# Token embedding, attention and a routed mixture-of-experts layer

A Trainium2 kernel in raw Bass, and a series of changes to it. Each change is traced through the code, then its result is given.

The kernel embeds 16 sequences of 128 tokens, runs attention over them in four chunks of four, routes each token to four experts, and sums the expert outputs onto `h`. Each engine has its own program in one block, and named semaphores taken through `s(...)` carry the order between engines and, for the most part, between dependent instructions of one engine. In the expert phase, rounds of `RING` = 8 tiles run: for each tile, Sync loads 128 dispatched rows into `x_t`, TensorE transposes them (`tile_in`) and multiplies by W1 (`tile_up`) and W2 (`tile_down`), and GPSIMD scatters the results to `y_rows`. ScalarE copies W1 and the biases, and VectorE copies W2, of each tile's expert into one of two `w_now` slots, two tiles ahead of use. Each of these two engines applies bias and ReLU to one half of the hidden units, and ScalarE scales the outputs into `y_t`.

## The inputs

The reference program's inputs, by name, type and shape:

~~~text
x: int32 [16, 128]
L0_tok_token_table: float32 [15, 128]
L0_tok_pos_table: float32 [1024, 128]
L0_tok_row_table: float32 [30, 64]
L0_tok_col_table: float32 [30, 64]
L0_tok_w_spatial: float32 [128, 128]
L0_tok_ln_gamma: float32 [128]
L0_tok_ln_beta: float32 [128]
L0_attn_W_q: float32 [128, 128]
L0_attn_W_k: float32 [128, 128]
L0_attn_W_v: float32 [128, 128]
L0_attn_W_o: float32 [128, 128]
L0_attn_ln_gamma: float32 [128]
L0_attn_ln_beta: float32 [128]
L0_ffn_g1: float32 [128, 8]
L0_ffn_g2: float32 [8, 128, 8]
L0_ffn_W1: float32 [8, 8, 128, 256]
L0_ffn_b1: float32 [8, 8, 256]
L0_ffn_W2: float32 [8, 8, 256, 128]
L0_ffn_b2: float32 [8, 8, 128]
~~~

## The kernel

This version passes the check below. Parts that the changes do not touch are left out, as marked.

~~~python
from contextlib import ExitStack
import numpy as np
import concourse.bass as bass
from concourse import mybir
F32 = mybir.dt.float32
BF16 = mybir.dt.bfloat16
I32 = mybir.dt.int32
U32 = mybir.dt.uint32
ALU = mybir.AluOpType
ACT = mybir.ActivationFunctionType
AX_X = mybir.AxisListType.X
PAD, BOS, EOS, ROW, SEP = 10, 11, 12, 13, 14
LAST_COLOR = 9
LN_EPS = 1e-5
NOT_A_GRID = 64.0
RSQRT_MAGIC = 1597463007.0
BELOW_ALL = -3.0e38
def tower_kernel(nc, x, token_table, pos_table, row_table, col_table, w_spatial, tok_gamma, tok_beta,
                 W_q, W_k, W_v, W_o, attn_gamma, attn_beta, g1, g2, W1, b1, W2, b2, out):
    B, T = x.shape
    D = token_table.shape[1]
    VOCAB = token_table.shape[0]
    MAX_H = row_table.shape[0]
    MAX_W = col_table.shape[0]
    HALF = D // 2
    H = 8
    HD = D // H
    HG = 32
    G = g1.shape[1]
    E = g2.shape[2]
    NE = G * E
    NR = 1 + G
    FF = W1.shape[3]
    FC = FF // 128
    P = 128
    N = B * T
    CH = 4
    NCH = B // CH
    PICKS = 4
    REGION = N + P
    ROWLEN = D + 4
    NT = NE + (N * PICKS - NE) // P
    RING = 8
    NT = -(-NT // RING) * RING
    assert T == P and D == P and FC == 2
    x_rows = nc.dram_tensor("dispatched_rows", [NE * REGION + P, ROWLEN], F32, kind="Internal").ap()
    y_rows = nc.dram_tensor("expert_outputs", [N * PICKS, D], F32, kind="Internal").ap()
    with ExitStack() as ctx:
        def sb(name, shape, dt=F32):
            return ctx.enter_context(nc.sbuf_tensor(name, shape, dt))
        def psum(name):
            return ctx.enter_context(nc.psum_tensor(name, [P, 512], F32))
        def sem(name):
            return ctx.enter_context(nc.semaphore(name))
        def area(name, words):
            whole = sb(name, [P, words])
            used = [0]
            def take(shape, dt=F32):
                n = int(np.prod(shape[1:])) * mybir.dt.size(dt) // 4
                lo = used[0]
                used[0] += n
                assert used[0] <= words, (name, used[0])
                v = whole[0:shape[0], lo:lo + n]
                if dt != F32:
                    v = v.bitcast(dt)
                dims = " ".join(f"d{i}" for i in range(len(shape) - 1))
                return v.rearrange(f"p ({dims}) -> p {dims}", **{f"d{i}": d for i, d in enumerate(shape[1:-1])})
            def again():
                used[0] = 0
# ... lines 70 to 89 left out
        EW = FF + FC + FC * D
        experts = sb("experts", [P, NE, EW])
        h = sb("h", [P, B, D])
        xa_mean = sb("xa_mean", [P, B])
# ... lines 94 to 106 left out
        rc_T = take([P, 96])
        b1_raw = take([NE, FF])
        table = take([96, D])
        ids = take([96, T], I32)
# ... lines 111 to 113 left out
        codes = take([96, T], BF16)
        codes_by_seq = take([96, B, T], BF16)
        onehot = take([96, B, T])
        again()
        xa = take([P, CH, D])
        xaT = take([P, 2, P])
        qT = take([P, 2, P])
        k_heads = take([P, 2, H, P])
        v_heads = take([P, 2, H, HG])
        neg_max = take([P, 2, H])
        row_sum = take([P, 2, H])
        row_inv = take([P, 2, H])
        probs = take([P, 2, H, P])
        probsT = take([P, H, P])
        cT_heads = take([P, 2, P])
        cx = take([P, 2, D])
        cxT = take([P, 2, P])
        again()
        w_now = take([P, 2, EW])
        x_t = take([P, RING, ROWLEN])
        xT_t = take([P, 2, P])
        hT_t = take([P, 2, FC, P])
        y_t = take([P, RING, D])
        combT = take([NE, 512])
        tile_cnt = take([P, NE])
        tile_cnt_i = take([P, NE], I32)
        tile_end = take([P, NE])
        tile_le = take([P, NE])
        tile_lc = take([P, NE])
        picked_n = take([P, NE])
        tile_tab = take([P, 4])
        tab_e = take([1, P], I32)
        tab_r = take([1, P], I32)
        pad_at = take([1, NE], I32)
        y_in = experts[:].rearrange("p e w -> p (e w)")[:, 0:N * PICKS].rearrange("p (c n) -> p c n", c=NCH)
        y = sb("y", [P, CH, D])
        yn = sb("yn", [P, CH, D])
# ... lines 151 to 173 left out
        S = [psum("S0"), psum("S1")]
        PT = [psum("PT0"), psum("PT1")]
        M0, M1, M2, M3 = psum("M0"), psum("M1"), psum("M2"), psum("M3")
        spread_bank, emb_bank = (S[0], S[1], PT[0], PT[1]), (M0, M1, M2, M3)
        x_bank, h_bank, y_bank = S, (PT, (M0, M1)), (M2, M3)
        names = {}
        def s(name):
            if name not in names:
                names[name] = sem(name)
            return names[name]
        def at(t, b):
            return t[:, b] if isinstance(b, int) else t[:, bass.ds(b, 1)].squeeze(1)
        def some(t, b, n):
            return t[:, b:b + n] if isinstance(b, int) else t[:, bass.ds(b, n)]
        def ge(eng, name, n):
            if not (isinstance(n, int) and n <= 0):
                eng.wait_ge(s(name), n)
        def rounds(eng, n, body):
            body(0)
            with eng.Fori(1, n) as it:
                body(it)
        class Steps:
            def __init__(self, eng, name, per):
                self.eng, self.sem, self.per, self.k, self.round = eng, s(name), per, 0, 0
            def start(self, r):
                assert self.k in (0, self.per), (self.k, self.per)
                self.k, self.round = 0, r
            def did(self, ins):
                ins.then_inc(self.sem, 1)
                self.k += 1
            def ready(self):
                self.eng.wait_ge(self.sem, self.round * self.per + self.k)
            def then(self, ins):
                self.did(ins)
                self.ready()
        W_SP, W_Q, W_K, W_V, W_O = range(5)
        def across(ap):
            return ap.partition_broadcast(P)
        block = ctx.enter_context(nc.Block())
        @block.sync
        def _(sp):
            sp.wait_ge(s("ids_zero"), 1)
            for k in range(3):
                sp.dma_start(ids[32 * k:32 * k + B, :], x).then_inc(s("ids_in"), 16)
            for i, w in enumerate((w_spatial, W_q, W_k, W_v, W_o)):
                sp.dma_start(w_raw[:, i, :], w).then_inc(s("w_in"), 16)
# ... lines 220 to 231 left out
            for g in range(G):
                sp.dma_start(experts[:, g * E:(g + 1) * E, 0:FF], W1[g].rearrange("e d f -> d e f")
                             ).then_inc(s("experts_in"), 16)
                sp.dma_start(experts[:, g * E:(g + 1) * E, FF + FC:EW],
                             W2[g].rearrange("e (p c) d -> p e (c d)", c=FC)).then_inc(s("experts_in"), 16)
            sp.wait_ge(s("pad_rows_ready"), 1)
            sp.dma_start(x_rows[NE * REGION:NE * REGION + P, :], pad_rows[:]).then_inc(s("padded"), 16)
            regs = [sp.alloc_register(f"row{r}") for r in range(RING)]
            def pad(it):
                lo = slice(it * RING, it * RING + RING) if isinstance(it, int) else bass.ds(it * RING, RING)
                sp.load(regs, pad_at[0:1, lo])
                for r in range(RING):
                    row = sp.snap(regs[r], min_val=0, max_val=NE * REGION - P)
                    sp.dma_start(x_rows[bass.ds(row, P), :], pad_rows[:]).then_inc(s("padded"), 16)
            def rows_in(it):
                lo = slice(it * RING, it * RING + RING) if isinstance(it, int) else bass.ds(it * RING, RING)
                sp.load(regs, tab_r[0:1, lo])
                for r in range(RING):
                    row = sp.snap(regs[r], min_val=0, max_val=NE * REGION)
                    ge(sp, f"y_stored{r}", it * 16)
                    sp.dma_start(x_t[:, r, :], x_rows[bass.ds(row, P), :]).then_inc(s(f"tile_loaded{r}"), 16)
            PADS = NE // RING
            sp.wait_ge(s("table_ready"), 3)
            pad(0)
            sp.wait_ge(s("padded"), 16 * (1 + RING))
# ... lines 257 to 266 left out
            for r in range(RING):
                sp.wait_ge(s(f"y_stored{r}"), 16 * (NT // RING))
            for c in range(NCH):
                sp.dma_start(y_in[:, c, :].rearrange("p (q n) -> p q n", q=CH),
# ... lines 271 to 273 left out
        def _(pool):
# ... lines 275 to 328 left out
            with pool.Fori(0, NCH) as c:
                pool.wait_ge(s("payload_ready"), chunk_rows)
                pool.reg_add(chunk_rows, chunk_rows, CH + 4)
                for q in range(CH):
                    for j in range(PICKS):
                        nc.gpsimd.indirect_dma_start(
                            x_rows, bass.IndirectOffsetOnAxis(ap=pick_row[:, q, j:j + 1], axis=0),
                            payload[:, q, j, :], None).then_inc(s("dispatched"), 16)
            out_tiles = [pool.alloc_register(f"out_tiles{k}") for k in range(2)]
            last_row = pool.to_reg(N * PICKS - 1)
            for k in range(2):
                pool.reg_mov(out_tiles[k], 1)
            with pool.Fori(0, NT // RING) as it:
                for r in range(RING):
                    pool.wait_ge(s(f"y_tile{r % 2}"), out_tiles[r % 2])
                    pool.reg_add(out_tiles[r % 2], out_tiles[r % 2], 1)
                    nc.gpsimd.indirect_dma_start(
                        y_rows, bass.IndirectOffsetOnAxis(ap=x_t[:, r, D:D + 1].bitcast(U32), axis=0),
                        y_t[:, r, :], None, bounds_check=last_row, oob_is_err=False
                    ).then_inc(s(f"y_stored{r}"), 16)
        @block.tensor
        def _(pe):
# ... lines 351 to 371 left out
            pe.wait_ge(s("w_T"), 5)
            pe.wait_ge(s("b1T"), FC)
            for c in range(NCH):
                pe.wait_ge(s("onehot"), c + 1)
# ... lines 376 to 378 left out
            def x_transpose(b, j):
                pe.wait_ge(s("xa"), b + 1)
                nc.tensor.transpose(M0[:, 0:128], xa[:, j, :], ident[:]).then_inc(s("xaT_ps"), 1)
            def qkv(b, j):
                pe.wait_ge(s("xaT"), b + 1)
                ge(pe, "k_heads", 2 * b)
                nc.tensor.matmul(M2[:, 0:128], w_T[:, W_K, :], xaT[:, j % 2, :], start=True, stop=True
                                 ).then_inc(s("k_ps"), 1)
                ge(pe, "v_heads", b)
                nc.tensor.matmul(M1[:, 0:128], w_T[:, W_Q, :], xaT[:, j % 2, :], start=True, stop=True)
                nc.tensor.matmul(M1[:, 128:256], xaT[:, j % 2, :], w_T[:, W_V, :], start=True, stop=True
                                 ).then_inc(s("qv_ps"), 1)
            def scores(b, j):
                pe.wait_ge(s("qT"), b + 1)
                for k in range(2):
                    pe.wait_ge(s("k_heads"), 2 * b + k + 1)
                    ge(pe, "probs", 2 * b - 1 + k)
                    nc.tensor.matmul(S[k][:, :], qT[:, j % 2, :], k_heads[:, j % 2, 4 * k:4 * k + 4, :].rearrange(
                        "p h s -> p (h s)"), start=True, stop=True).then_inc(s(f"scores{k}"), 1)
            def probs_transpose(b, j):
                for k in range(2):
                    pe.wait_ge(s("probs"), 2 * b + k + 1)
                    ge(pe, f"probsT{k}", b)
                    for i in range(4):
                        ins = nc.tensor.transpose(PT[k][:, 128 * i:128 * i + 128], probs[:, j % 2, 4 * k + i, :],
                                                  ident[:])
                    ins.then_inc(s(f"probsT_ps{k}"), 1)
# ... lines 406 to 415 left out
            def context_back(b, j):
                pe.wait_ge(s("cT_heads"), b + 1)
                for k in range(2):
                    ins = nc.tensor.transpose(M3[:, 256 + 128 * k:384 + 128 * k], cT_heads[:, k, :], ident[:])
                ins.then_inc(s("c_ps"), 1)
            def out_proj(b, j):
                pe.wait_ge(s("cx"), b + 1)
                nc.tensor.transpose(M0[:, 128:256], cx[:, j % 2, :], ident[:]).then_inc(s("cxT_ps"), 1)
                pe.wait_ge(s("cxT"), b + 1)
                nc.tensor.matmul(M3[:, 0:128], cxT[:, j % 2, :], w_T[:, W_O, :], start=True, stop=True
                                 ).then_inc(s("o_ps"), 1)
# ... lines 427 to 437 left out
            def router_ranks(c):
                pe.wait_ge(s("router_consts"), 9)
                pe.wait_ge(s("picked"), c + 1)
                ge(pe, "picked_all", c)
                for q in range(CH):
                    o = M2[:, NE * q:NE * (q + 1)]
# ... lines 444 to 449 left out
            def chunk(c):
                last = isinstance(c, int) and c == NCH - 1
                for j in range(CH):
                    b = c * CH + j
                    probs_transpose(b, j)
                    if not (last and j + 2 >= CH):
                        x_transpose(b + 2, (j + 2) % CH)
                    if not (last and j + 1 >= CH):
                        scores(b + 1, (j + 1) % CH)
                    context(b, j)
                    if not (last and j + 2 >= CH):
                        qkv(b + 2, (j + 2) % CH)
                    context_back(b, j)
                    out_proj(b, j)
                    if not (isinstance(c, int) and c == 0):
                        if j == 2:
                            ge(pe, "k_heads", 2 * b + 6 if not last else 2 * B)
                            router_logits(c - 1)
                        if j == 3:
                            ge(pe, "k_heads", 2 * b + 6 if not last else 2 * B)
                            router_ranks(c - 1)
            x_transpose(0, 0)
# ... lines 472 to 476 left out
            with pe.Fori(1, NCH - 1) as c:
                chunk(c)
            chunk(NCH - 1)
            router_logits(NCH - 1)
            router_ranks(NCH - 1)
            pe.wait_ge(s("picked_all"), NCH)
            nc.tensor.matmul(M2[:, 448:512], ones[:], picked_before[:], start=True, stop=True
                             ).then_inc(s("counts_ps"), 1)
            pe.wait_ge(s("tile_tab"), 2)
            for k in range(2):
                nc.tensor.matmul(M2[0:1, 128 * k:128 * k + 128], tile_tab[:, k:k + 1], ident[:], start=True,
                                 stop=True).then_inc(s("tab_ps"), 1)
            def tile_in(it, r):
                pe.wait_ge(s(f"tile_loaded{r}"), it * 16 + 16)
                nc.tensor.transpose(x_bank[r % 2][:, 0:128], x_t[:, r, 0:D], ident[:]).then_inc(s("xT_t_ps"), 1)
            def tile_up(it, r):
                pe.wait_ge(s("xT_t"), it * RING + r + 1)
                pe.wait_ge(s("w1_now"), it * RING + r + 1)
                w1 = w_now[:, r % 2, 0:FF].rearrange("d (p c) -> d c p", c=FC)
                for k in range(FC):
                    nc.tensor.matmul(h_bank[k][r % 2][:, 0:128], w1[:, k, :], xT_t[:, r % 2, :], start=True,
                                     stop=True).then_inc(s(f"h_ps{k}"), 1)
            def tile_down(it, r):
                pe.wait_ge(s("w2_now"), it * RING + r + 1)
                ge(pe, f"y_tile{r % 2}", it * (RING // 2) + r // 2)
                w2 = w_now[:, r % 2, FF + FC:EW].rearrange("p (c d) -> p c d", c=FC)
                for k in range(FC):
                    pe.wait_ge(s(f"hT{k}"), it * RING + r + 1)
                    ins = nc.tensor.matmul(y_bank[r % 2][:, 0:128], hT_t[:, r % 2, k, :], w2[:, k, :],
                                           start=(k == 0), stop=(k == FC - 1))
                ins.then_inc(s("y_ps"), 1)
            def ahead(stage, it, r, last):
                if r < RING:
                    stage(it, r)
                elif not last:
                    stage(it + 1, r - RING)
            def tiles(it, last):
                for r in range(RING):
                    ahead(tile_in, it, r + 2, last)
                    ahead(tile_up, it, r + 1, last)
                    tile_down(it, r)
            pe.wait_ge(s("b2_in"), 16)
            for c in range(NCH):
                ge(pe, "combT", c)
                for q in range(CH):
                    ins = nc.tensor.transpose(S[0][0:NE, 128 * q:128 * q + 128], combine[:, c * CH + q, :], ident[:])
                ins.then_inc(s("combT_ps"), 1)
                pe.wait_ge(s("combT"), c + 1)
                ge(pe, "bias_added", c)
                for q in range(CH):
                    ins = nc.tensor.matmul(S[1][:, 128 * q:128 * q + 128], combT[:, 128 * q:128 * q + 128], b2_sb[:],
                                           start=True, stop=True)
                ins.then_inc(s("bias_ps"), 1)
            pe.wait_ge(s("bias_added"), NCH)
            pe.wait_ge(s("table_ready"), 3)
            tile_in(0, 0)
            tile_in(0, 1)
            tile_up(0, 0)
            tiles(0, False)
            with pe.Fori(1, NT // RING - 1) as it:
                tiles(it, False)
            tiles(NT // RING - 1, True)
        @block.scalar
        def _(act):
            act.wait_ge(s("wT"), 5)
            for i in range(5):
                src = M0[:, 128 * i:128 * i + 128] if i < 4 else M1[:, 0:128]
                nc.scalar.activation(w_T[:, i, :], src, ACT.Copy, scale=HD ** -0.5 if i == W_Q else 1.0
                                     ).then_inc(s("w_T"), 1)
            def x_copy(b, j):
                act.wait_ge(s("xaT_ps"), b + 1)
                nc.scalar.copy(xaT[:, j % 2, :], M0[:, 0:128]).then_inc(s("xaT"), 1)
            def qv_copy(b, j):
                act.wait_ge(s("qv_ps"), b + 1)
                nc.scalar.copy(qT[:, j % 2, :], M1[:, 0:128]).then_inc(s("qT"), 1)
                if isinstance(b, int) and b == 0:
                    act.wait_ge(s("v_zero"), 1)
                nc.scalar.copy(v_heads[:, j % 2, :, 0:HD], M1[:, 128:256].rearrange("p (h d) -> p h d", d=HD)
                               ).then_inc(s("v_heads"), 1)
            def exps(b, j, k):
                act.wait_ge(s("neg_max"), 2 * b + k + 1)
                for i in range(4):
                    ins = nc.scalar.activation(probs[:, j % 2, 4 * k + i, :], S[k][:, 128 * i:128 * i + 128], ACT.Exp,
                                               bias=neg_max[:, j % 2, 4 * k + i:4 * k + i + 1],
                                               accum_out=row_sum[:, j % 2, 4 * k + i:4 * k + i + 1])
                ins.then_inc(s("probs"), 1)
            def probsT_copy(b, j):
                for k in range(2):
                    act.wait_ge(s(f"probsT_ps{k}"), b + 1)
                    ge(act, "cT_ps", b)
                    nc.scalar.copy(probsT[:, 4 * k:4 * k + 4, :].rearrange("p h t -> p (h t)"), PT[k][:, :]
                                   ).then_inc(s(f"probsT{k}"), 1)
            def context_copy(b, j):
                act.wait_ge(s("cT_ps"), b + 1)
                ge(act, "c_ps", b)
                nc.scalar.copy(cT_heads[:, :, :].rearrange("p k t -> p (k t)"), M3[:, 0:256]
                               ).then_inc(s("cT_heads"), 1)
            def cxT_copy(b, j):
                act.wait_ge(s("cxT_ps"), b + 1)
                nc.scalar.copy(cxT[:, j % 2, :], M0[:, 128:256]).then_inc(s("cxT"), 1)
            def for_router(c):
                act.wait_ge(s("h1_here"), c + 1)
                nc.scalar.copy(some(h, c * CH, CH), yn[:]).then_inc(s("h1_kept"), 1)
                for q in range(CH):
                    act.wait_ge(s("xfT_ps"), c * CH + q + 1)
                    nc.scalar.copy(xfT[:], M0[:, 128:256]).then_inc(s("xfT"), 1)
                act.wait_ge(s("router_consts"), 9)
                ge(act, "dispatched", c * (16 * CH * PICKS))
                for q in range(CH):
                    nc.scalar.copy(payload[:, q, :, 0:D], xf[:, q, :].unsqueeze(1).broadcast_to([P, PICKS, D])
                                   ).then_inc(s("payload_ready"), 1)
            def gaps(c):
                act.wait_ge(s("top_gap"), c + 1)
                nc.scalar.activation(w_pair[1][:], w_pair[1][:], ACT.Exp).then_inc(s("gap_exp"), 1)
            def chunk(c):
                last = isinstance(c, int) and c == NCH - 1
                for j in range(CH):
                    b = c * CH + j
                    probsT_copy(b, j)
                    if not (last and j + 2 >= CH):
                        x_copy(b + 2, (j + 2) % CH)
                    context_copy(b, j)
                    if not (last and j + 2 >= CH):
                        qv_copy(b + 2, (j + 2) % CH)
                    if not (last and j + 1 >= CH):
                        exps(b + 1, (j + 1) % CH, 0)
                    cxT_copy(b, j)
                    if not (last and j + 1 >= CH):
                        exps(b + 1, (j + 1) % CH, 1)
                    if not (isinstance(c, int) and c == 0):
                        if j == 2:
                            for_router(c - 1)
# ... lines 609 to 615 left out
            exps(0, 0, 1)
            chunk(0)
            with act.Fori(1, NCH - 1) as c:
                chunk(c)
            chunk(NCH - 1)
            for_router(NCH - 1)
            gaps(NCH - 1)
            for c in range(NCH):
                act.wait_ge(s("combT_ps"), c + 1)
                ge(act, "bias_ps", c)
                nc.scalar.copy(combT[:], S[0][0:NE, 0:512]).then_inc(s("combT"), 1)
            act.wait_ge(s("table_ready"), 3)
            act.wait_ge(s("experts_in"), 16 * 2 * G)
            act.wait_ge(s("b1T"), FC)
            regs = [act.alloc_register(f"expert{r}") for r in range(RING)]
            def w1_copy(r, i):
                e = act.snap(regs[r], min_val=0, max_val=NE - 1)
                if i is not None:
                    act.wait_ge(s("hT0"), i - 1)
                    act.wait_ge(s("hT1"), i - 1)
                nc.scalar.copy(w_now[:, r % 2, 0:FF + FC], experts[:, bass.ds(e, 1), 0:FF + FC].squeeze(1)
                               ).then_inc(s("w1_now"), 1)
            def relu(it, r):
                act.wait_ge(s("w1_now"), it * RING + r + 1)
                act.wait_ge(s("h_ps0"), it * RING + r + 1)
                nc.scalar.activation(hT_t[:, r % 2, 0, :], h_bank[0][r % 2][:, 0:128], ACT.Relu,
                                     bias=w_now[:, r % 2, FF:FF + 1]).then_inc(s("hT0"), 1)
            def outputs(it, r):
                ge(act, f"y_stored{r}", it * 16)
                act.wait_ge(s("y_ps"), it * RING + r + 1)
                nc.scalar.activation(y_t[:, r, :], y_bank[r % 2][:, 0:128], ACT.Copy, scale=x_t[:, r, D + 1:D + 2]
                                     ).then_inc(s(f"y_tile{r % 2}"), 1)
            def ids_in(it):
                lo = slice(it * RING, it * RING + RING) if isinstance(it, int) else bass.ds(it * RING, RING)
                act.load(regs, tab_e[0:1, lo])
            def tiles(it, last):
                for r in range(RING):
                    relu(it, r)
                    if r < RING - 2:
                        w1_copy(r + 2, it * RING + r + 2)
                    elif not last:
                        if r == RING - 2:
                            ids_in(it + 1)
                        w1_copy(r + 2 - RING, it * RING + r + 2)
                    outputs(it, r)
            ids_in(0)
            w1_copy(0, None)
            w1_copy(1, None)
            tiles(0, False)
            with act.Fori(1, NT // RING - 1) as it:
                tiles(it, False)
            tiles(NT // RING - 1, True)
            for c in range(NCH):
                act.wait_ge(s("summed"), c + 1)
                act.dma_start(out[c * CH:(c + 1) * CH].rearrange("q p d -> p q d"), h[:, c * CH:(c + 1) * CH, :]
                              ).then_inc(s("stored"), 16)
            act.wait_ge(s("stored"), 16 * NCH)
        @block.vector
        def _(dve):
            V = nc.vector
            newton = Steps(dve, "newton_steps", 10)
            moments = Steps(dve, "moments_steps", 6)
            def mean_var(rnd, n, mean_, lo=0):
                even, odd = stats[:, lo:lo + n, 0:3], stats[:, lo:lo + n, 3:6]
                a_, b_, s_, v_ = nt_a[:, 0:n], nt_b[:, 0:n], nt_s[:, 0:n], var[:, 0:n]
                moments.start(rnd)
                moments.did(V.tensor_tensor(a_, even[:, :, 1], odd[:, :, 1], ALU.add))
                moments.did(V.tensor_tensor(b_, even[:, :, 1], odd[:, :, 1], ALU.subtract))
                moments.then(V.scalar_tensor_tensor(s_, even[:, :, 2], D * LN_EPS, odd[:, :, 2], ALU.add, ALU.add))
                moments.did(V.tensor_scalar(mean_, a_, 0.5, None, ALU.mult))
                moments.then(V.scalar_tensor_tensor(b_, b_, 0.25, b_, ALU.mult, ALU.mult))
                moments.then(V.scalar_tensor_tensor(v_, s_, 1.0 / D, b_, ALU.mult, ALU.add))
            def inv_std(rnd, n, dst):
                v_, y_, a_, b_ = var[:, 0:n], nt_y[:, 0:n], nt_a[:, 0:n], nt_b[:, 0:n]
                newton.start(rnd)
                newton.then(V.tensor_scalar(y_.bitcast(I32), v_.bitcast(I32), -0.5, RSQRT_MAGIC, ALU.mult, ALU.add))
                for k in range(3):
                    newton.then(V.tensor_tensor(a_, y_, y_, ALU.mult))
                    newton.then(V.scalar_tensor_tensor(b_, a_, -0.5, v_, ALU.mult, ALU.mult))
                    newton.then(V.scalar_tensor_tensor(y_ if k < 2 else dst, b_, 1.5, y_, ALU.add, ALU.mult))
            dve.wait_ge(s("wT"), 6)
            dve.wait_ge(s("rc_zero"), 1)
            V.tensor_copy(rc_T[0:HALF, 32:32 + MAX_H], M2[0:HALF, 0:MAX_H]).then_inc(s("rcT_ready"), 1)
            V.tensor_copy(rc_T[HALF:D, 64:64 + MAX_W], M2[HALF:D, 0:MAX_W]).then_inc(s("rcT_ready"), 1)
            dve.wait_ge(s("b1T_ps"), FC)
            for k in range(FC):
                V.tensor_copy(experts[:, :, FF + k], M3[:, 128 * k:128 * k + NE]).then_inc(s("b1T"), 1)
            tk = Steps(dve, "token_steps", 24)
            tk.start(0)
            dve.wait_ge(s("ids_in"), 48)
            one_m = fl[7]
            tk.then(V.tensor_copy(tok[:], ids[:]))
            for i, v in enumerate((BOS, SEP, ROW, EOS, PAD)):
                tk.then(V.tensor_scalar(fl[i][:], tok[:], float(v), None, ALU.is_equal))
            is_bos, is_sep, is_row, is_eos, is_pad, color = fl[0], fl[1], fl[2], fl[3], fl[4], fl[5]
            tk.then(V.tensor_scalar(color[:], tok[:], float(LAST_COLOR), None, ALU.is_le))
            for r_ in run:
                tk.then(V.memset(r_[:, 0:1], 0.0))
# ... lines 714 to 743 left out
            def wide_d(v, n):
                return v[:].unsqueeze(1).broadcast_to([P, n, D])
# ... lines 746 to 774 left out
            LN_ROUNDS = 2
            def normed_in(b, j):
                V.tensor_scalar(xa[:, j, :], at(h, b), some(xa_mean, b, 1), some(xa_rstd, b, 1), ALU.subtract,
                                ALU.mult).then_inc(s("xa"), 1)
            def keys(b, j):
                dve.wait_ge(s("k_ps"), b + 1)
                for k in range(2):
                    V.tensor_tensor(k_heads[:, j % 2, 4 * k:4 * k + 4, :],
                                    M2[:, 0:128].unsqueeze(1).broadcast_to([P, 4, P]),
                                    head_mask[:, 4 * k:4 * k + 4].unsqueeze(2).broadcast_to([P, 4, P]), ALU.mult
                                    ).then_inc(s("k_heads"), 1)
            def maxima(b, j):
                for k in range(2):
                    dve.wait_ge(s(f"scores{k}"), b + 1)
                    V.tensor_reduce(neg_max[:, j % 2, 4 * k:4 * k + 4], S[k][:, :].rearrange("p (h s) -> p h s", h=4),
                                    AX_X, ALU.max, negate=True).then_inc(s("neg_max"), 1)
            def normed_context(b, j):
                dve.wait_ge(s("probs"), 2 * b + 2)
                V.reciprocal(row_inv[:, j % 2, :], row_sum[:, j % 2, :]).then_inc(s("row_inv"), 1)
                dve.wait_ge(s("row_inv"), b + 1)
                dve.wait_ge(s("c_ps"), b + 1)
                V.tensor_tensor(cx[:, j % 2, :].rearrange("p (h d) -> p h d", d=HD),
                                M3[:, 256:512].rearrange("p (h d) -> p h d", d=HG)[:, :, 0:HD],
                                row_inv[:, j % 2, :].unsqueeze(2).broadcast_to([P, H, HD]), ALU.mult
                                ).then_inc(s("cx"), 1)
            def residual(b, j):
                dve.wait_ge(s("o_ps"), b + 1)
                V.tensor_tensor(y[:, j, :], M3[:, 0:128], xa[:, j, :], ALU.add).then_inc(s("y"), 1)
            def residual_stats(b, j):
                dve.wait_ge(s("y"), b + 1)
                V.bn_stats(stats[:, j, :], y[:, j, :]).then_inc(s("y_stats"), 1)
# ... lines 806 to 808 left out
            def attention_norm(c):
                dve.wait_ge(s("y_stats"), c * CH + CH)
                mean_var(c * 2 + LN_ROUNDS, CH, mean[:, 0:CH])
                inv_std(c * 2 + LN_ROUNDS, CH, rstd[:, 0:CH])
                ge(dve, "h1_kept", c)
                for q in range(CH):
                    V.tensor_scalar(yn[:, q, :], y[:, q, :], mean[:, q:q + 1], rstd[:, q:q + 1], ALU.subtract,
                                    ALU.mult).then_inc(s("y_norm"), 1)
# ... lines 817 to 825 left out
            def hidden_norm(c):
                dve.wait_ge(s("h1_stats"), c * CH + CH)
                mean_var(c * 2 + LN_ROUNDS + 1, CH, mean[:, 0:CH], CH)
                inv_std(c * 2 + LN_ROUNDS + 1, CH, rstd[:, 0:CH])
                for q in range(CH):
                    V.tensor_scalar(xf[:, q, :], yn[:, q, :], mean[:, q:q + 1], rstd[:, q:q + 1], ALU.subtract,
                                    ALU.mult).then_inc(s("xf"), 1)
            RG = CH * NR
            def wide(v):
                return v.unsqueeze(2).broadcast_to([P, RG, E])
            def best(src, one_hot, value):
                route.then(V.tensor_reduce(value[:], src[:], AX_X, ALU.max))
                route.then(V.tensor_tensor(rt_a[:], src[:], wide(value[:]), ALU.is_ge))
                route.then(V.tensor_tensor(rt_b[:], rt_a[:], descending[:].unsqueeze(1).broadcast_to([P, RG, E]),
                                           ALU.mult))
                route.then(V.tensor_reduce(topi[:], rt_b[:], AX_X, ALU.max))
                route.then(V.tensor_tensor(one_hot[:], rt_b[:], wide(topi[:]), ALU.is_equal))
            def experts_of(t):
                return t[:].rearrange("p (a r) e -> p a r e", r=NR)[:, :, 1:NR, :]
            def groups_of(t):
                return t[:].rearrange("p (a r) e -> p a r e", r=NR)[:, :, 0, :]
            def by_tile(t):
                return t.rearrange("p a (g e) -> p a g e", e=E)
            def times(dst, experts, groups):
                for q in range(CH):
                    ins = V.tensor_tensor(dst[:, q], experts[:, q], groups[:, q].unsqueeze(2).broadcast_to([P, G, E]),
                                          ALU.mult)
                return ins
            def take_logits(c):
                dve.wait_ge(s("logits_ps"), c + 1)
                V.tensor_copy(logits[:].rearrange("p r e -> p (r e)"), M2[:, 0:RG * E]).then_inc(s("logits"), 1)
            def first_picks(c):
                dve.wait_ge(s("router_consts"), 9)
                dve.wait_ge(s("logits"), c + 1)
                route.start(c)
                best(logits, oh[0], top[0])
                route.then(V.scalar_tensor_tensor(rest[:], oh[0][:], BELOW_ALL, logits[:], ALU.mult, ALU.add))
            def second_picks(c):
                best(rest, oh[1], top[1])
                V.tensor_tensor(w_pair[1][:], top[1][:], top[0][:], ALU.subtract).then_inc(s("top_gap"), 1)
                route.then(V.tensor_tensor(rt_a[:], oh[0][:], oh[1][:], ALU.add))
                times(by_tile(picked[:]), experts_of(rt_a), groups_of(rt_a)).then_inc(s("picked"), 1)
# ... lines 868 to 912 left out
            def chunk(c):
                last = isinstance(c, int) and c == NCH - 1
                post = not (isinstance(c, int) and c == 0)
                for j in range(CH):
# ... lines 917 to 932 left out
                    residual_stats(b, j)
                    if not (last and j + 3 >= CH):
                        normed_in(b + 3, (j + 3) % CH)
                    if post and j == 2:
# ... lines 937 to 962 left out
            tt.then(V.tensor_copy(counts, M2[:, 448:512]))
            tt.then(V.tensor_scalar(tile_cnt_i[:], counts, float(P - 1), None, ALU.add))
            tt.then(V.tensor_scalar(tile_cnt_i[:], tile_cnt_i[:], 7, None, ALU.logical_shift_right))
            tt.then(V.tensor_copy(tile_cnt[:], tile_cnt_i[:]))
            tt.then(V.tensor_tensor_scan(tile_end[:], ones_ne[:], tile_cnt[:], 0.0, ALU.mult, ALU.add))
            tt.then(V.tensor_scalar(tile_le[:], tile_end[:], lane[:, 0:1], None, ALU.is_le))
            tt.then(V.tensor_reduce(tile_tab[:, 0:1], tile_le[:], AX_X, ALU.add))
            V.tensor_tensor(pad_at[0:1, :], counts[0:1, :], region_start[0:1, :], ALU.add
                            ).then_inc(s("table_ready"), 1)
            tt.then(V.tensor_tensor(tile_lc[:], tile_le[:], tile_cnt[:], ALU.mult))
            tt.then(V.tensor_reduce(tile_tab[:, 2:3], tile_lc[:], AX_X, ALU.add))
            tt.then(V.tensor_tensor(tile_tab[:, 3:4], lane[:], tile_tab[:, 2:3], ALU.subtract))
            tt.then(V.tensor_scalar(tile_tab[:, 3:4], tile_tab[:, 3:4], float(P), None, ALU.mult))
            tt.then(V.scalar_tensor_tensor(tile_tab[:, 1:2], tile_tab[:, 0:1], float(REGION), tile_tab[:, 3:4],
                                           ALU.mult, ALU.add))
            V.tensor_scalar(tile_tab[:, 1:2], tile_tab[:, 1:2], float(NE * REGION), None, ALU.min
                            ).then_inc(s("tile_tab"), 1)
            V.tensor_scalar(tile_tab[:, 0:1], tile_tab[:, 0:1], float(NE - 1), None, ALU.min
                            ).then_inc(s("tile_tab"), 1)
            dve.wait_ge(s("tab_ps"), 2)
            V.tensor_copy(tab_e[0:1, :], M2[0:1, 0:128]).then_inc(s("table_ready"), 1)
            V.tensor_copy(tab_r[0:1, :], M2[0:1, 128:256]).then_inc(s("table_ready"), 1)
            for c in range(NCH):
                dve.wait_ge(s("bias_ps"), c + 1)
                dve.wait_ge(s("h1_kept"), c + 1)
                V.tensor_tensor(h[:, c * CH:(c + 1) * CH, :], h[:, c * CH:(c + 1) * CH, :],
                                S[1][:, :].rearrange("p (a d) -> p a d", a=CH), ALU.add).then_inc(s("bias_added"), 1)
            dve.wait_ge(s("experts_in"), 16 * 2 * G)
            dve.wait_ge(s("table_ready"), 3)
            regs = [dve.alloc_register(f"expert_v{r}") for r in range(RING)]
            def ids_in(it):
                lo = slice(it * RING, it * RING + RING) if isinstance(it, int) else bass.ds(it * RING, RING)
                dve.load(regs, tab_e[0:1, lo])
            def w2_copy(r, i):
                e = dve.snap(regs[r], min_val=0, max_val=NE - 1)
                if i is not None:
                    dve.wait_ge(s("y_ps"), i - 1)
                V.tensor_copy(w_now[:, r % 2, FF + FC:EW], experts[:, bass.ds(e, 1), FF + FC:EW].squeeze(1)
                              ).then_inc(s("w2_now"), 1)
            def xT_copy(it, r):
                dve.wait_ge(s("xT_t_ps"), it * RING + r + 1)
                V.tensor_copy(xT_t[:, r % 2, :], x_bank[r % 2][:, 0:128]).then_inc(s("xT_t"), 1)
            def relu(it, r):
                dve.wait_ge(s("h_ps1"), it * RING + r + 1)
                V.tensor_scalar(hT_t[:, r % 2, 1, :], h_bank[1][r % 2][:, 0:128], w_now[:, r % 2, FF + 1:FF + 2], 0.0,
                                ALU.add, ALU.max).then_inc(s("hT1"), 1)
            def tiles(it, last):
                for r in range(RING):
                    if r + 1 < RING:
                        xT_copy(it, r + 1)
                    elif not last:
                        xT_copy(it + 1, 0)
                    relu(it, r)
                    if r < RING - 2:
                        w2_copy(r + 2, it * RING + r + 2)
                    elif not last:
                        if r == RING - 2:
                            ids_in(it + 1)
                        w2_copy(r + 2 - RING, it * RING + r + 2)
            ids_in(0)
            w2_copy(0, None)
            w2_copy(1, None)
            xT_copy(0, 0)
            tiles(0, False)
            with dve.Fori(1, NT // RING - 1) as it:
                tiles(it, False)
            tiles(NT // RING - 1, True)
            fin = Steps(dve, "sum_steps", PICKS - 1)
            for c in range(NCH):
                dve.wait_ge(s(f"y_in{c}"), 16)
                fin.start(c)
                picks = y_in[:, c, :].rearrange("p (q j d) -> p q j d", q=CH, j=PICKS)
                hc = h[:, c * CH:(c + 1) * CH, :]
                for j in range(PICKS):
                    ins = V.tensor_tensor(hc, hc, picks[:, :, j, :], ALU.add)
                    if j < PICKS - 1:
                        fin.then(ins)
                ins.then_inc(s("summed"), 1)
_INS = ["x", "L0_tok_token_table", "L0_tok_pos_table", "L0_tok_row_table", "L0_tok_col_table", "L0_tok_w_spatial",
        "L0_tok_ln_gamma", "L0_tok_ln_beta", "L0_attn_W_q", "L0_attn_W_k", "L0_attn_W_v", "L0_attn_W_o",
        "L0_attn_ln_gamma", "L0_attn_ln_beta", "L0_ffn_g1", "L0_ffn_g2", "L0_ffn_W1", "L0_ffn_b1", "L0_ffn_W2",
        "L0_ffn_b2"]
_OUT = ((16, 128, 128), "float32")
def kernel(**inputs):
# ... lines 1047 to 1052 left out
    for name in _INS:
        a = _np.ascontiguousarray(inputs[name])
        arrays[f"in_{name}_dram"] = a
        args.append(nc.dram_tensor(f"in_{name}_dram", a.shape, _mybir.dt.from_np(a.dtype), kind="ExternalInput").ap())
    shape, dtype = _OUT
    args.append(nc.dram_tensor("out_0_dram", shape, _mybir.dt.from_np(_np.dtype(dtype)), kind="ExternalOutput").ap())
# ... lines 1059 to 1062 left out
~~~

## The check

Each version is built for the chip and then run in the instruction-level simulator with its race detector on. The run must end, and the outputs must be finite and agree with the reference within bounds. A version can fail by a data race (a PSUM bank conflict among them), a semaphore race, a deadlock, NaN or inf, wrong values, a read of memory that it has not written, or a refusal by the build. The simulator fills memory that was never written with NaN and refuses most reads of bytes that still belong to an earlier tile.

## Change 1, to the kernel above

~~~diff
--- before.py
+++ after.py
@@ -631,16 +631,14 @@
             def w1_copy(r, i):
                 e = act.snap(regs[r], min_val=0, max_val=NE - 1)
                 if i is not None:
-                    act.wait_ge(s("hT0"), i - 1)
                     act.wait_ge(s("hT1"), i - 1)
                 nc.scalar.copy(w_now[:, r % 2, 0:FF + FC], experts[:, bass.ds(e, 1), 0:FF + FC].squeeze(1)
                                ).then_inc(s("w1_now"), 1)
-            def relu(it, r):
+            def tile(it, r):
                 act.wait_ge(s("w1_now"), it * RING + r + 1)
                 act.wait_ge(s("h_ps0"), it * RING + r + 1)
                 nc.scalar.activation(hT_t[:, r % 2, 0, :], h_bank[0][r % 2][:, 0:128], ACT.Relu,
                                      bias=w_now[:, r % 2, FF:FF + 1]).then_inc(s("hT0"), 1)
-            def outputs(it, r):
                 ge(act, f"y_stored{r}", it * 16)
                 act.wait_ge(s("y_ps"), it * RING + r + 1)
                 nc.scalar.activation(y_t[:, r, :], y_bank[r % 2][:, 0:128], ACT.Copy, scale=x_t[:, r, D + 1:D + 2]
@@ -650,14 +648,13 @@
                 act.load(regs, tab_e[0:1, lo])
             def tiles(it, last):
                 for r in range(RING):
-                    relu(it, r)
                     if r < RING - 2:
                         w1_copy(r + 2, it * RING + r + 2)
                     elif not last:
                         if r == RING - 2:
                             ids_in(it + 1)
                         w1_copy(r + 2 - RING, it * RING + r + 2)
-                    outputs(it, r)
+                    tile(it, r)
             ids_in(0)
             w1_copy(0, None)
             w1_copy(1, None)
~~~

The change merges the ScalarE functions `relu` and `outputs` into one function `tile`, issues `w1_copy` for the tile two ahead before it, and drops `w1_copy`'s wait on `hT0`. Two things are to be checked: whether `hT1` can reach `i - 1` without work that ScalarE issues later, and whether the bias column of `w_now` that `tile` reads still holds that tile's own expert.

With r = 0, `w1_copy(r + 2, it * RING + r + 2)` waits for `hT1` >= 1. VectorE's `relu` adds that after `h_ps1` >= 1, which `tile_up(0, 0)` supplies from the prologue's `w1_copy(0, None)`. For a later tile r, the `w2_copy` ahead of VectorE's `relu` needs `y_ps` >= r and so `hT0` >= r, and ScalarE has already issued `tile` for tiles 0 to r - 1. No circle closes here.

The copy for tile 2 writes `w_now[:, r % 2, 0:FF + FC]` in slot 0, and column `FF` of that slot is tile 0's bias. It is issued before the activation of tile 0, which reads `bias=w_now[:, r % 2, FF:FF + 1]` after waiting for `w1_now` >= 1. The copy for tile 2 is the third increment, so nothing orders its write before the read. The Trainium skill's page "VectorE: DVE Perf Modes" reports a ScalarE accumulator output read stale by the next instruction without a semaphore.

This is a data race on slot 0. Tile 0 could also receive tile 2's bias, but values are compared only after the run.

Verdict: it fails with a data race.

Result: the version failed with a data race.

~~~text
RaceCondition: Single-core race (core 0)
READ(stage_area) without proper synchronization with prior op WRITE(stage_area) which is Activation instruction #292, but this READ is only synchronized with Activation instructions through #290.
Prior Instruction I-2318 : ACT TensorCopy out=[dt.float32@stage_area_set:[[7472, 128], [1, 258]]] in=[dt.float32@experts_set:R[Activation_tmp_2323][[32896, 128], [1, 258]]]  update:S[w1_now]++1
Current Instruction I-2327 : ACT Activation wait:S[h_ps0]>=1 out=[dt.float32@stage_area_set+2340:[[7472, 128], [1, 128]]] in=[dt.float32@PT0_set:[[512, 128], [1, 128]], dt.float32@stage_area_set+256:[[7472, 128], [1, 1]], 1, 0] func=ActivationFunctionType.Relu  update:S[hT0]++1
~~~

## Change 2, to the kernel above

This one passes the check and is taken as given; a later change starts from it.

~~~diff
--- before.py
+++ after.py
@@ -510,7 +510,10 @@
                     stage(it, r)
                 elif not last:
                     stage(it + 1, r - RING)
+            regs = [pe.alloc_register(f"expert_p{r}") for r in range(RING)]
             def tiles(it, last):
+                lo = slice(it * RING, it * RING + RING) if isinstance(it, int) else bass.ds(it * RING, RING)
+                pe.load(regs, tab_e[0:1, lo])
                 for r in range(RING):
                     ahead(tile_in, it, r + 2, last)
                     ahead(tile_up, it, r + 1, last)
@@ -529,6 +532,7 @@
                 ins.then_inc(s("bias_ps"), 1)
             pe.wait_ge(s("bias_added"), NCH)
             pe.wait_ge(s("table_ready"), 3)
+            pe.wait_ge(s("experts_in"), 16 * 2 * G)
             tile_in(0, 0)
             tile_in(0, 1)
             tile_up(0, 0)
~~~

## Change 3, to the kernel above

~~~diff
--- before.py
+++ after.py
@@ -631,7 +631,6 @@
             def w1_copy(r, i):
                 e = act.snap(regs[r], min_val=0, max_val=NE - 1)
                 if i is not None:
-                    act.wait_ge(s("hT0"), i - 1)
                     act.wait_ge(s("hT1"), i - 1)
                 nc.scalar.copy(w_now[:, r % 2, 0:FF + FC], experts[:, bass.ds(e, 1), 0:FF + FC].squeeze(1)
                                ).then_inc(s("w1_now"), 1)
~~~

The change removes ScalarE's wait on `hT0` from `w1_copy` and keeps its wait on `hT1`. Two things are to be checked: whether the remaining waits order both `tile_up` matmuls' reads of the `w_now` slot before the copy overwrites it, and whether ScalarE's own `relu` has finished reading its bias from that slot by then.

For tile i the copy refills slot i % 2, last used by tile i - 2. The two `tile_up` matmuls of that tile add to `h_ps0` and `h_ps1`. ScalarE's own `relu` for tile i - 2, earlier in its program, waited for `h_ps0` >= i - 1. VectorE's `relu` waits for `h_ps1` >= i - 1 before it adds to `hT1`, so `act.wait_ge(s("hT1"), i - 1)` covers the second matmul. Both matmul reads are ordered before the copy.

ScalarE is a reader too. Its `relu` for tile 0 reads `bias=w_now[:, r % 2, FF:FF + 1]` from slot 0 and signals its end on `hT0`. The next instruction, the copy for tile 2, writes columns `0:FF + FC` of slot 0, which include `FF`, after waiting only for `hT1` >= 1.

VectorE reaches that count after `w2_copy(0, None)`, `w2_copy(1, None)` and two `xT_copy` calls, none of which needs `hT0`. `hT1` can be 1 while `hT0` is 0. The Trainium skill's page "ScalarE: Activation LUTs" states that back-to-back activations overlap, so queue order does not end the read. The write races with it.

Verdict: it fails with a data race.

Result: the version failed with a data race.

~~~text
RaceCondition: Single-core race (core 0)
WRITE(stage_area) without proper synchronization with prior op READ(stage_area) which is Activation instruction #292, but this WRITE is only synchronized with Activation instructions through #290.
Prior Instruction I-2317 : ACT Activation wait:S[h_ps0]>=1 out=[dt.float32@stage_area_set+2340:[[7472, 128], [1, 128]]] in=[dt.float32@PT0_set:[[512, 128], [1, 128]], dt.float32@stage_area_set+256:[[7472, 128], [1, 1]], 1, 0] func=ActivationFunctionType.Relu  update:S[hT0]++1
Current Instruction I-2321 : ACT TensorCopy out=[dt.float32@stage_area_set:[[7472, 128], [1, 258]]] in=[dt.float32@experts_set:R[Activation_tmp_2326][[32896, 128], [1, 258]]]  update:S[w1_now]++1
~~~

## Change 4, on top of change 2

~~~diff
--- before.py
+++ after.py
@@ -41,6 +41,7 @@
     ROWLEN = D + 4
     NT = NE + (N * PICKS - NE) // P
     RING = 8
+    W_BUFS = 4
     NT = -(-NT // RING) * RING
     assert T == P and D == P and FC == 2
     x_rows = nc.dram_tensor("dispatched_rows", [NE * REGION + P, ROWLEN], F32, kind="Internal").ap()
@@ -129,7 +130,7 @@
         cx = take([P, 2, D])
         cxT = take([P, 2, P])
         again()
-        w_now = take([P, 2, EW])
+        w_now = take([P, W_BUFS, FF + FC])
         x_t = take([P, RING, ROWLEN])
         xT_t = take([P, 2, P])
         hT_t = take([P, 2, FC, P])
@@ -492,14 +493,14 @@
             def tile_up(it, r):
                 pe.wait_ge(s("xT_t"), it * RING + r + 1)
                 pe.wait_ge(s("w1_now"), it * RING + r + 1)
-                w1 = w_now[:, r % 2, 0:FF].rearrange("d (p c) -> d c p", c=FC)
+                w1 = w_now[:, r % W_BUFS, 0:FF].rearrange("d (p c) -> d c p", c=FC)
                 for k in range(FC):
                     nc.tensor.matmul(h_bank[k][r % 2][:, 0:128], w1[:, k, :], xT_t[:, r % 2, :], start=True,
                                      stop=True).then_inc(s(f"h_ps{k}"), 1)
             def tile_down(it, r):
-                pe.wait_ge(s("w2_now"), it * RING + r + 1)
+                e = pe.snap(regs[r], min_val=0, max_val=NE - 1)
                 ge(pe, f"y_tile{r % 2}", it * (RING // 2) + r // 2)
-                w2 = w_now[:, r % 2, FF + FC:EW].rearrange("p (c d) -> p c d", c=FC)
+                w2 = experts[:, bass.ds(e, 1), FF + FC:EW].squeeze(1).rearrange("p (c d) -> p c d", c=FC)
                 for k in range(FC):
                     pe.wait_ge(s(f"hT{k}"), it * RING + r + 1)
                     ins = nc.tensor.matmul(y_bank[r % 2][:, 0:128], hT_t[:, r % 2, k, :], w2[:, k, :],
@@ -635,9 +636,9 @@
             def w1_copy(r, i):
                 e = act.snap(regs[r], min_val=0, max_val=NE - 1)
                 if i is not None:
-                    act.wait_ge(s("hT0"), i - 1)
-                    act.wait_ge(s("hT1"), i - 1)
-                nc.scalar.copy(w_now[:, r % 2, 0:FF + FC], experts[:, bass.ds(e, 1), 0:FF + FC].squeeze(1)
+                    ge(act, "hT0", i - W_BUFS + 1)
+                    ge(act, "hT1", i - W_BUFS + 1)
+                nc.scalar.copy(w_now[:, r % W_BUFS, :], experts[:, bass.ds(e, 1), 0:FF + FC].squeeze(1)
                                ).then_inc(s("w1_now"), 1)
             def relu(it, r):
                 act.wait_ge(s("w1_now"), it * RING + r + 1)
@@ -655,16 +656,16 @@
             def tiles(it, last):
                 for r in range(RING):
                     relu(it, r)
-                    if r < RING - 2:
-                        w1_copy(r + 2, it * RING + r + 2)
+                    if r < RING - W_AHEAD:
+                        w1_copy(r + W_AHEAD, it * RING + r + W_AHEAD)
                     elif not last:
-                        if r == RING - 2:
+                        if r == RING - W_AHEAD:
                             ids_in(it + 1)
-                        w1_copy(r + 2 - RING, it * RING + r + 2)
-                    outputs(it, r)
+                        w1_copy(r + W_AHEAD - RING, it * RING + r + W_AHEAD)
+            W_AHEAD = W_BUFS - 1
             ids_in(0)
-            w1_copy(0, None)
-            w1_copy(1, None)
+            for r in range(W_AHEAD):
+                w1_copy(r, None)
             tiles(0, False)
             with act.Fori(1, NT // RING - 1) as it:
                 tiles(it, False)
@@ -991,42 +992,32 @@
                 dve.wait_ge(s("h1_kept"), c + 1)
                 V.tensor_tensor(h[:, c * CH:(c + 1) * CH, :], h[:, c * CH:(c + 1) * CH, :],
                                 S[1][:, :].rearrange("p (a d) -> p a d", a=CH), ALU.add).then_inc(s("bias_added"), 1)
-            dve.wait_ge(s("experts_in"), 16 * 2 * G)
-            dve.wait_ge(s("table_ready"), 3)
-            regs = [dve.alloc_register(f"expert_v{r}") for r in range(RING)]
-            def ids_in(it):
-                lo = slice(it * RING, it * RING + RING) if isinstance(it, int) else bass.ds(it * RING, RING)
-                dve.load(regs, tab_e[0:1, lo])
-            def w2_copy(r, i):
-                e = dve.snap(regs[r], min_val=0, max_val=NE - 1)
-                if i is not None:
-                    dve.wait_ge(s("y_ps"), i - 1)
-                V.tensor_copy(w_now[:, r % 2, FF + FC:EW], experts[:, bass.ds(e, 1), FF + FC:EW].squeeze(1)
-                              ).then_inc(s("w2_now"), 1)
             def xT_copy(it, r):
                 dve.wait_ge(s("xT_t_ps"), it * RING + r + 1)
                 V.tensor_copy(xT_t[:, r % 2, :], x_bank[r % 2][:, 0:128]).then_inc(s("xT_t"), 1)
             def relu(it, r):
                 dve.wait_ge(s("h_ps1"), it * RING + r + 1)
-                V.tensor_scalar(hT_t[:, r % 2, 1, :], h_bank[1][r % 2][:, 0:128], w_now[:, r % 2, FF + 1:FF + 2], 0.0,
-                                ALU.add, ALU.max).then_inc(s("hT1"), 1)
+                V.tensor_scalar(hT_t[:, r % 2, 1, :], h_bank[1][r % 2][:, 0:128],
+                                w_now[:, r % W_BUFS, FF + 1:FF + 2], 0.0, ALU.add, ALU.max).then_inc(s("hT1"), 1)
+            def outputs(it, r):
+                ge(dve, f"y_stored{r}", it * 16)
+                dve.wait_ge(s("y_ps"), it * RING + r + 1)
+                V.tensor_scalar(y_t[:, r, :], y_bank[r % 2][:, 0:128], x_t[:, r, D + 1:D + 2], None, ALU.mult
+                                ).then_inc(s(f"y_tile{r % 2}"), 1)
+            def ahead(stage, it, r, last):
+                if r < RING:
+                    stage(it, r)
+                elif not last:
+                    stage(it + 1, r - RING)
             def tiles(it, last):
                 for r in range(RING):
-                    if r + 1 < RING:
-                        xT_copy(it, r + 1)
-                    elif not last:
-                        xT_copy(it + 1, 0)
-                    relu(it, r)
-                    if r < RING - 2:
-                        w2_copy(r + 2, it * RING + r + 2)
-                    elif not last:
-                        if r == RING - 2:
-                            ids_in(it + 1)
-                        w2_copy(r + 2 - RING, it * RING + r + 2)
-            ids_in(0)
-            w2_copy(0, None)
-            w2_copy(1, None)
+                    ahead(xT_copy, it, r + 2, last)
+                    ahead(relu, it, r + 1, last)
+                    outputs(it, r)
+            dve.wait_ge(s("table_ready"), 3)
             xT_copy(0, 0)
+            xT_copy(0, 1)
+            relu(0, 0)
             tiles(0, False)
             with dve.Fori(1, NT // RING - 1) as it:
                 tiles(it, False)
~~~

The change gives `w_now` four slots of W1 and biases, lets `tile_down` read W2 directly from `experts`, and moves `outputs` from ScalarE to VectorE. Two things are to be checked: whether each `w_now` slot's readers have finished when `w1_copy` refills it, and whether `tile_down` has finished reading an `hT_t` slot before either `relu` rewrites it, now that ScalarE no longer waits on `y_ps`.

`w1_copy` for tile i fills slot i % 4, last used by tile i - 4, and waits for `hT0` and `hT1` >= i - 3. That suffices for `tile_up` and VectorE's `relu`, which index `r % W_BUFS`. ScalarE's `relu` keeps the line of the version it starts from, `bias=w_now[:, r % 2, FF:FF + 1]`, so for tile 2 it reads slot 0. With `W_AHEAD` = 3, ScalarE issues copies 0, 1, 2, relu 0, copy 3, relu 1, copy 4, relu 2. Copy 4 writes slot 0 and is the fifth `w1_now` increment, while relu 2 waits for only 3. Nothing orders that write before the read, which is a data race. Slot 0 is also the wrong slot for tile 2, but values are compared only after the run.

An `hT_t` slot for tile i was last read by `tile_down` of tile i - 2. VectorE's `relu` follows its `outputs` for i - 2, which waits for `y_ps` >= i - 1. ScalarE's waits for `h_ps0` >= i + 1 from a matmul issued after that `tile_down`, and the Trainium skill's page "TensorE: Matmul & The Clock Gate" has matmuls complete in program order. This place holds.

Verdict: it fails with a data race.

Result: the version failed with a data race.

~~~text
RaceCondition: Single-core race (core 0)
READ(stage_area) without proper synchronization with prior op WRITE(stage_area) which is Activation instruction #296, but this READ is only synchronized with Activation instructions through #293.
Prior Instruction I-2713 : ACT TensorCopy out=[dt.float32@stage_area_set:[[7472, 128], [1, 258]]] in=[dt.float32@experts_set:R[Activation_tmp_2718][[32896, 128], [1, 258]]]  update:S[w1_now]++1
Current Instruction I-2722 : ACT Activation wait:S[h_ps0]>=3 out=[dt.float32@stage_area_set+2344:[[7472, 128], [1, 128]]] in=[dt.float32@PT0_set:[[512, 128], [1, 128]], dt.float32@stage_area_set+256:[[7472, 128], [1, 1]], 1, 0] func=ActivationFunctionType.Relu  update:S[hT0]++1
~~~
